# A change to a kernel

A Trainium2 kernel in raw Bass. Each change is traced through the code before it is run; then its result is given, and at the end why.

## The inputs

From the reference program:

~~~python
kernel_name = 'mk_gnn_resnorm_d1_gnn_r64_1eed80'
_drawn_inputs = setup_inputs
def setup_inputs(seed: int=0):
    np.random.seed(seed)
    _w = jnp.asarray
    def _rec_inputs():
        import jax
        import jax.numpy as jnp
        _gk = jax.random.key(seed)
        x = -0.0006008 + 1.001 * jax.random.normal(jax.random.fold_in(_gk, 1), (100000, 128), jnp.float32)
        src = jax.random.randint(jax.random.fold_in(_gk, 2), (50000,), 0, 100000, jnp.int32)
        dst = jax.random.randint(jax.random.fold_in(_gk, 3), (50000,), 0, 100000, jnp.int32)
        _o = jnp.argsort(dst, stable=True)
        src = src[_o]
        dst = dst[_o]
        edge_attr_64 = -0.000128692 + 0.999872 * jax.random.normal(jax.random.fold_in(_gk, 12), (50000, 64), jnp.float32)
        return (x, src, dst, edge_attr_64)
    x, src, dst, edge_attr_64 = _rec_inputs()
    def _L0_gnn_setup():
        import jax, jax.numpy as jnp
        import numpy as np
        N_NODES = 20000
        N_EDGES = 10000
        D_NODE = 128
        D_EDGE = 64
        D_OUT = 128
        key = jax.random.key(seed)
        ks = jax.random.split(key, 7)
        feats_node = jax.random.normal(ks[0], (N_NODES, D_NODE), dtype=jnp.float32)
        feats_edge = jax.random.normal(ks[1], (N_EDGES, D_EDGE), dtype=jnp.float32)
        Wn = 0.5 * jax.random.normal(ks[2], (D_OUT, D_NODE), dtype=jnp.float32)
        We = 0.5 * jax.random.normal(ks[3], (D_OUT, D_EDGE), dtype=jnp.float32)
        Wa = 0.5 * jax.random.normal(ks[4], (1, 3 * D_OUT), dtype=jnp.float32)
        src = jax.random.randint(ks[5], (N_EDGES,), 0, N_NODES, dtype=jnp.int32)
        dst = jax.random.randint(ks[6], (N_EDGES,), 0, N_NODES, dtype=jnp.int32)
        return {'feats_node': feats_node, 'feats_edge': feats_edge, 'Wn': Wn, 'We': We, 'Wa': Wa, 'src': src, 'dst': dst}
    _L0_gnn_all = _L0_gnn_setup()
    _L0_gnn_in = {k: v for k, v in _L0_gnn_all.items() if k in ('Wn', 'We', 'Wa')}
    del _L0_gnn_all
    return {'x': x, 'src': src, 'dst': dst, 'edge_attr_64': edge_attr_64, 'L0_gnn_Wn': _L0_gnn_in['Wn'], 'L0_gnn_We': _L0_gnn_in['We'], 'L0_gnn_Wa': _L0_gnn_in['Wa']}
def setup_inputs(seed=0):
    import zlib
    import numpy as np
    out = dict(_drawn_inputs(seed))
    spreads = {}
    factors = {}
    for name, (base, spread) in spreads.items():
        noise = np.random.default_rng([zlib.crc32(name.encode()), seed]).standard_normal(out[name].shape)
        drawn = base * np.exp(spread * noise) if base else spread * noise
        out[name] = jnp.asarray(drawn.astype(out[name].dtype))
    for name, factor in factors.items():
        out[name] = (out[name] * factor).astype(out[name].dtype)
    return out
~~~

## The kernel

This version passes the check below. Parts that the changes do not touch are left out, as marked.

~~~python
import numpy as np
import concourse.bass as bass
from concourse import mybir
from contextlib import ExitStack
fp32 = mybir.dt.float32
fp16 = mybir.dt.float16
bf16 = mybir.dt.bfloat16
i32 = mybir.dt.int32
ALU = mybir.AluOpType
ACT = mybir.ActivationFunctionType
AX = mybir.AxisListType
P = 128
RUN = 200
PAD = 256
GT = 3
GN = GT * P
UG = 2
UW = 2 * UG
# ... lines 19 to 35 stand in the diff
FAR = 1 << 20
EPS = 1e-5
SLOPE = 0.2
def gnn_layer(nc, x, src, dst, edge, Wn, We, Wa, out):
    N, D = x.shape
    E, DE = edge.shape
    NT = -(-N // P)
    LAST = N - (NT - 1) * P
    NG = -(-N // GN)
    NB = -(-NG // P)
    NU = -(-NG // UG)
    TAIL = NU - 1
    TAIL_TILES = NT - UT * TAIL
    NR = E // RUN
    assert E % RUN == 0 and E % 16 == 0 and D == P and NG == UG * TAIL + 1 and TAIL_TILES == 2
# ... lines 51 to 60 left out
    def windows(u):
        return 2 if u == TAIL else UW
    def tiles(u):
        return TAIL_TILES if u == TAIL else UT
    def groups(u):
        return 1 if u == TAIL else UG
    def group_tiles(u):
# ... lines 68 to 74 stand in the diff
    batch_of = {u: k for k, batch in enumerate(batches) for u in batch}
    subs = []
    for batch in batches:
        for a in range(batch[0], batch[-1] + 1, SUB):
            subs.append(range(a, min(a + SUB, batch[-1] + 1)))
    sub_of = {u: s for s, units in enumerate(subs) for u in units}
    AGG = {}
    for k, batch in enumerate(batches):
        for u in batch:
# ... lines 84 to 90 stand in the diff
    block_of = {u: j for j, block in enumerate(blocks) for u in block}
# ... lines 92 to 111 stand in the diff
    assert all(AGG[u] - (u + 1) < ZR and NORM[u] + 2 + LOADS - u <= XR for u in range(TAIL))
    dst_pad = nc.dram_tensor("dst_pad", (E + PAD,), i32, kind="Internal").ap()
    src_pad = nc.dram_tensor("src_pad", (E + PAD,), i32, kind="Internal").ap()
    score_pad = nc.dram_tensor("score_pad", (E + PAD,), fp32, kind="Internal").ap()
# ... lines 116 to 118 left out
    with ctx:
        def sb(name, shape, dt=fp32):
            return ctx.enter_context(nc.sbuf_tensor(name, shape, dt))
        def pb(name):
            return ctx.enter_context(nc.psum_tensor(name, [P, 512], fp32))
        def sem(name):
            return ctx.enter_context(nc.semaphore(name))
        ident = sb("ident", [P, P])
        ones = sb("ones", [P, P])
        node_iota = sb("node_iota", [P, 2 * P + 1])
# ... lines 129 to 135 left out
        zs_ring = sb("zs_ring", [P, ZR, UW, D + 1])
        PRELOAD, ROWS_AT_UNIT, EDGES_AT_UNIT = 6, 16, 19
# ... lines 138 to 196 left out
        rel_cols = sb("rel_cols", [P, NB * P, 2])
# ... lines 198 to 210 left out
        src_rows = sb("src_rows", [P, GR, UW, D])
        src_t = sb("src_t", [D, 2, UW * P])
        rel_bc = sb("rel_bc", [P, RR, UW * P], fp16)
        match = sb("match", [P, MR, 2, UW * P], bf16)
# ... lines 215 to 226 stand in the diff
        z = sb("z", [R, P])
        m_run = sb("m_run", [R, P])
        m_seg = sb("m_seg", [R, P])
        z_sub = sb("z_sub", [R, P])
        ex = sb("ex", [R, P])
        s_run = sb("s_run", [R, P])
        s_seg = sb("s_seg", [R, P])
        sum_cols = sb("sum_cols", [P, R])
        inv_cols = sb("inv_cols", [P, R])
        K = RB * UT
# ... lines 237 to 250 left out
        y_bank = [pb(f"y_bank{i}") for i in range(3)]
# ... lines 252 to 316 left out
        sums_ready = sem("sums_ready")
        softmax_cols = sem("softmax_cols")
        w_ready = sem("w_ready")
# ... lines 320 to 327 stand in the diff
        rstd_ready = sem("rstd_ready")
        var_ready = sem("var_ready")
        log_ready = sem("log_ready")
# ... lines 331 to 334 left out
        def at_least(eng, sem, value):
            if value > 0:
                eng.wait_ge(sem, value)
        def x_tiles(u, k, n=1):
            return x_tail[:, k:k + n, :] if u == TAIL else x_ring[:, u % XR, k:k + n, :]
        def x_here(eng, u):
            if u == TAIL:
# ... lines 342 to 344 left out
        def load_x(sp, u):
            if u == TAIL:
# ... lines 347 to 350 left out
            at_least(sp, x_in[u % XS], 16 * (u // XS))
# ... lines 352 to 368 left out
        def prologue_sync(sp):
# ... lines 370 to 380 left out
            for to, a in ((dst_pad, far), (src_pad, none), (score_pad, none)):
                sp.dma_start(to[E:E + PAD].rearrange("(a b) -> a b", a=1),
                             a[:, :] if to is not score_pad else a[:, :].bitcast(fp32)).then_inc(pads_out, 16)
# ... lines 384 to 409 left out
        def prologue_gpsimd(pool):
# ... lines 411 to 416 left out
            nc.gpsimd.memset(ident[:, :], 0.0).then_inc(iotas, 1)
# ... lines 418 to 444 left out
        def prologue_tensor(pe):
# ... lines 446 to 450 left out
            for bank, w, a, b in ((z_bank[1], D, wa[:, 0:1].to_broadcast([P, P]), wn[:, :]),
# ... lines 452 to 455 left out
                last = nc.tensor.matmul(bank[:, 0:w], a, b, start=True, stop=True)
            last.then_inc(weights_ps, 1)
            pe.wait_ge(weights_sb, 1)
            def edge_chunk(c):
                pe.wait_ge(edge_t_arrived[c % 2], 16 * (c // 2 + 1))
                for b in range(PAIR_BANKS):
# ... lines 462 to 465 left out
                    for k in range(pairs):
                        u = b * Q + k
                        last = nc.tensor.transpose(
                            t_bank[n % 2][:, k * P:(k + 1) * P],
                            edge_t_in[:, c % 2, 2 * u:2 * u + 2, :].rearrange("p t d -> p (t d)"), ident[:, :])
                    last.then_inc(pairs_ps, 1)
                    if n >= 1:
                        edge_dots(n - 1)
            def edge_dots(n):
                c, b = divmod(n, PAIR_BANKS)
                pe.wait_ge(pairs_sb, n + 1)
                for k in range(min(Q, CH // 2 - b * Q)):
                    at = c * CH + 2 * (b * Q + k)
                    last = nc.tensor.matmul(y_bank[2][:, at:at + 2], src_t[:, n % 2, k * P:(k + 1) * P],
                                            v_edge2[:, :], start=True, stop=True)
                last.then_inc(score_ps, 1)
            def window_cols(ready, value, rows, first_n):
                pe.wait_ge(ready, value)
                for b in range(NB):
# ... lines 485 to 487 left out
                    nc.tensor.transpose((z_bank + y_bank)[n % 3][:, 0:P], rows[:, b, :], ident[:, :]).then_inc(cols_ps, 1)
# ... lines 489 to 499 left out
        def prologue_scalar(act):
# ... lines 501 to 510 left out
            for r in range(2):
                last = nc.scalar.activation(v_edge2[r * DE:(r + 1) * DE, r:r + 1],
                                            t_bank[0][r * DE:(r + 1) * DE, 0:1], ACT.Copy)
            last.then_inc(weights_sb, 1)
# ... lines 515 to 541 left out
            nc.scalar.activation(score[:, VC * CH:EP], y_bank[2][:, 0:TC * CH], ACT.Copy).then_inc(score_ready, 1)
        def dve_edges(v, c, part):
            now = edge_v_in[:, c % 2, :, :]
            if part == 0:
                v.wait_ge(edge_v_arrived[c % 2], 16 * (c // 2 + 1))
                nc.vector.tensor_tensor(
                    now, now, v_edge[:, :].rearrange("p (t d) -> p t d", t=1).to_broadcast([P, CH, DE]),
                    ALU.mult).then_inc(edge_products, 1)
            else:
                v.wait_ge(edge_products, c + 1)
                nc.vector.tensor_reduce(score[:, c * CH:(c + 1) * CH], now, axis=AX.X, op=ALU.add).then_inc(edge_v_used, 1)
        def prologue_vector(v):
            steps = [0]
            def chain(ins):
                steps[0] += 1
                ins.then_inc(dve, 1)
# ... lines 558 to 597 left out
            nc.vector.tensor_tensor(start_1[:, :], start_f[:, :], kept_0[:, :], ALU.add).then_inc(start_ready, 1)
            chain(nc.vector.tensor_tensor(valid[:, :, :], per_slot(node_iota[:, 0:P], P), per_group(kept_0[:, :], P),
                                          ALU.is_lt))
            nc.vector.scalar_tensor_tensor(out=rel_sel[:, 0:NB, :], in0=rel_0[:, :, 0:P], scalar=1.0,
                                           in1=valid[:, :, :], op0=ALU.add, op1=ALU.mult).then_inc(rel_ready, 1)
# ... lines 603 to 607 left out
            nc.vector.tensor_tensor(same[:, :, 0, 1:P], rel_0[:, :, 1:P], rel_0[:, :, 0:P - 1], ALU.is_equal)
# ... lines 609 to 617 left out
            nc.vector.tensor_single_scalar(rel_sel[:, NB:2 * NB, :], rel_1[:, :, :], float(-P), op=ALU.add).then_inc(rel_ready, 1)
            v.wait_ge(rel_ready, 2)
            nc.vector.tensor_scalar(rel_16[:, :, 1, :], rel_sel[:, NB:2 * NB, :], 1000.0, -1.0, ALU.min, ALU.max)
            nc.vector.tensor_tensor(same[:, :, 1, 1:P], rel_1[:, :, 1:P], rel_1[:, :, 0:P - 1],
                                    ALU.is_equal).then_inc(same_ready, 1)
            chain(nc.vector.tensor_single_scalar(low[:, :, :], rel_1[:, :, :], float(P + 1), op=ALU.is_ge))
            nc.vector.scalar_tensor_tensor(out=hit[:, NB:2 * NB, :], in0=rel_1[:, :, :], scalar=float(GN + 1),
                                           in1=low[:, :, :], op0=ALU.is_lt, op1=ALU.mult)
            chain(nc.vector.tensor_tensor(desc[:, NB:2 * NB, 1:P], rel_1[:, :, 1:P], rel_1[:, :, 0:P - 1], ALU.is_lt))
            nc.vector.tensor_reduce(tally[:, 0:1], hit[:, :, :], axis=AX.XY, op=ALU.add)
            nc.vector.tensor_reduce(tally[:, 1:2], desc[:, :, :], axis=AX.XY, op=ALU.add).then_inc(tally_ready, 1)
            v.wait_ge(cols_sb, 4 * NB)
            v.wait_ge(tally_ps, 1)
            chain(nc.vector.tensor_copy(verdict[:, :], row_bank[0:1, 0:2]))
            chain(nc.vector.tensor_single_scalar(verdict[:, 1:2], verdict[:, 1:2], 0.0, op=ALU.is_equal))
# ... lines 633 to 645 stand in the diff
            return len([n for n in range(u + 1) if p_norms(n)])
        def load_rel(sp, u):
            n = groups(u)
            if u >= RR:
                sp.wait_ge(match_ready, u - RR + 1)
            rows = bass.AP(tensor=rel_rows.tensor, offset=UG * u * 2 * P, ap=[[0, P], [1, n * 2 * P]])
            sp.dma_start(rel_bc[:, u % RR, 0:n * 2 * P], rows).then_inc(rel_in[u % RR], 16)
        def load_rows(sp, k):
            n = sum(windows(u) for u in batches[k])
            at = UW * batches[k][0]
# ... lines 656 to 658 left out
        def store(sp, u):
            sp.wait_ge(normed, u + 1)
            at_least(sp, normed_v, normed_by_v(u))
            at_least(sp, normed_p, normed_by_p(u))
            if u == TAIL:
                sp.dma_start(out[u * UT * P:u * UT * P + P, :], x_tail[:, 0, :]).then_inc(tail_stored, 16)
                sp.dma_start(out[N - LAST:N, :], x_tail[0:LAST, 1, :]).then_inc(tail_stored, 16)
                return
            at_least(sp, stored[u % XS], 16 * (u // XS))
            sp.dma_start(out[u * UT * P:(u + 1) * UT * P, :].rearrange("(k p) d -> p k d", p=P),
# ... lines 669 to 676 stand in the diff
                    load_rel(sp, t + RR)
                if t < VC - VP - 2:
                    load_edge(sp, VP + 2 + t)
                for u in range(PRELOAD + 2 * t, min(PRELOAD + 2 * t + 2, ROWS_AT_UNIT)):
# ... lines 681 to 686 left out
                if t == SCORES_AT - 2:
# ... lines 688 to 696 left out
                if 0 <= t - (SCORES_AT - 2) < SPREAD:
                    for u in range(ROWS_AT_UNIT + (t - SCORES_AT + 2) * (XR - ROWS_AT_UNIT) // SPREAD,
                                   ROWS_AT_UNIT + (t - SCORES_AT + 3) * (XR - ROWS_AT_UNIT) // SPREAD):
                        load_x(sp, u)
                if t - 3 in rows_from and rows_from[t - 3] + 2 < len(batches):
                    load_rows(sp, rows_from[t - 3] + 2)
            for slot in range(XS):
                sp.wait_ge(stored[slot], 16 * len(range(slot, TAIL, XS)))
            sp.wait_ge(tail_stored, 32)
        def fast_gpsimd(pool):
            for u in range(GR, NU):
                if u == SCORES_AT:
# ... lines 709 to 711 left out
                            pool.indirect_dma_start(
                                out=win_edge[:, b, j, :], out_offset=None, in_=score_pad.rearrange("(a b) -> a b", b=1),
                                in_offset=bass.IndirectOffsetOnAxis(ap=start[:, b:b + 1], axis=0)).then_inc(win_edge_in, 16)
                pool.wait_ge(src_ps, u - GR + 1)
# ... lines 716 to 742 stand in the diff
                tile = x_tiles(u, k).rearrange("p k d -> p (k d)")
                ins = nc.gpsimd.tensor_scalar(tile, tile, rstd[:, j % 3, at:at + 1], shift[:, j % 3, at:at + 1],
                                              ALU.mult, ALU.add)
            ins.then_inc(normed_p, 1)
        def pe_src(pe, u):
            pe.wait_ge(src_in[u % GR], 16 * UW * (u // GR) + 16 * windows(u))
            at_least(pe, src_sb, u - 1)
            for w in range(windows(u)):
                last = nc.tensor.transpose(t_bank[u % 2][:, w * P:(w + 1) * P], src_rows[:, u % GR, w, :], ident[:, :])
            last.then_inc(src_ps, 1)
        def act_src(act, u):
            n = windows(u) * P
            act.wait_ge(src_ps, u + 1)
            at_least(act, zs_ps, UG * (u - 1))
            nc.scalar.activation(src_t[:, u % 2, 0:n], t_bank[u % 2][:, 0:n], ACT.Copy).then_inc(src_sb, 1)
        def pe_project(pe, u, i):
            if i == 0:
                pe.wait_ge(src_sb, u + 1)
            at_least(pe, zs_sb, UG * (u - 1) + i + 1)
            for j in range(2):
                w = 2 * i + j
                last = nc.tensor.matmul(z_bank[i][:, j * (D + 1):(j + 1) * (D + 1)], src_t[:, u % 2, w * P:(w + 1) * P],
                                        wn_v[:, :], start=True, stop=True)
            last.then_inc(zs_ps, 1)
        def act_zs(act, u, i):
            act.wait_ge(zs_ps, UG * u + i + 1)
            if i == 0 and u >= ZR:
                act.wait_ge(y_ps, UG * (u - ZR) + UG)
# ... lines 771 to 774 left out
        def dve_dot(v, u, k):
# ... lines 776 to 778 left out
            ins = nc.vector.tensor_tensor_reduce(
# ... lines 780 to 782 left out
            if k == tiles(u) - 1:
                ins.then_inc(dots_done, 1)
# ... lines 785 to 801 left out
        def dve_match(v, u, m):
            n = windows(u) * P
            if m == 0:
                v.wait_ge(rel_in[u % RR], 16 * (u // RR + 1))
                if u >= MR:
                    v.wait_ge(b_ps, u - MR + 1)
            ins = nc.vector.tensor_single_scalar(match[:, u % MR, m, 0:n], rel_bc[:, u % RR, 0:n], tile_node[:, m:m + 1],
                                                 op=ALU.is_equal)
            if m == 1:
                ins.then_inc(match_ready, 1)
        def pe_b(pe, u):
# ... lines 813 to 817 left out
            for w in range(windows(u)):
# ... lines 819 to 821 left out
                for m in here:
                    last = nc.tensor.matmul(row_bank[:, at:at + 3], match[:, u % MR, m - j, w * P:(w + 1) * P],
                                            b_three[:, s % 2, b_slot(u, GT * i + m), :],
                                            start=(m == here[0]), stop=(m == here[-1]))
            last.then_inc(b_ps, 1)
        def dve_rows(v, k, part):
# ... lines 828 to 831 left out
            if part == 0:
                v.wait_ge(b_ps, c + 1)
                nc.vector.tensor_reduce(
                    b_edge[:, 0:n], row_bank[:, 0:3 * n].rearrange("p (w t) -> p w t", t=3),
                    axis=AX.X, op=ALU.add).then_inc(b_summed, 1)
            if part == 1:
                v.wait_ge(b_summed, k + 1)
                v.wait_ge(zs_sb, UG * c + groups(c))
                at = 0
                while a + at // UW <= c:
# ... lines 842 to 845 left out
                    if full:
                        last = nc.vector.tensor_tensor(
# ... lines 848 to 850 left out
                    if w > full:
                        last = nc.vector.tensor_tensor(ab_cols[:, at + full:at + w], b_edge[:, at + full:at + w],
                                                       zs_ring[:, (u + full // UW) % ZR, 0:w - full, D], ALU.add)
                    at += UW * more
                last.then_inc(ab_ready, 1)
# ... lines 856 to 858 left out
            if part == 3:
                v.wait_ge(ab_row, k + 1)
                nc.vector.tensor_tensor(zt[0:n, :], row_bank[0:n, ROWS_COLS:ROWS_COLS + P], rows[:, P + 2:2 * P + 2],
                                        ALU.add).then_inc(rowstep, 1)
            if part == 4:
                v.wait_ge(rowstep, base + 1)
                nc.vector.scalar_tensor_tensor(out=z[0:n, :], in0=zt[0:n, :], scalar=SLOPE, in1=zt[0:n, :],
                                               op0=ALU.mult, op1=ALU.max).then_inc(rowstep, 1)
            if part == 5:
                v.wait_ge(rowstep, base + 2)
                nc.vector.tensor_tensor_scan(m_run[0:n, :], pen[0:n, 0:P], z[0:n, :], 0.0,
                                             ALU.add, ALU.max).then_inc(rowstep, 1)
            if part == 6:
                v.wait_ge(rowstep, base + 3)
                nc.vector.tensor_tensor_scan(m_seg[0:n, ::-1], pen[0:n, P:0:-1], m_run[0:n, ::-1], 0.0,
                                             ALU.add, ALU.max).then_inc(rowstep, 1)
# ... lines 875 to 877 left out
            if part == 8:
                v.wait_ge(ex_ready, k + 1)
                nc.vector.tensor_tensor_scan(s_run[0:n, :], rows[:, 0:P], ex[0:n, :], 0.0,
                                             ALU.mult, ALU.add).then_inc(rowstep, 1)
            if part == 9:
                v.wait_ge(rowstep, base + 5)
                nc.vector.tensor_tensor_scan(s_seg[0:n, ::-1], rows[:, P:0:-1], s_run[0:n, ::-1], 0.0,
                                             ALU.mult, ALU.max).then_inc(sums_ready, 1)
# ... lines 886 to 892 left out
            if part == 12:
                v.wait_ge(rowstep, base + 7)
                if k >= 4:
                    v.wait_ge(select_ready, batches[k - 4][-1] + 1)
                nc.vector.tensor_tensor(w_cols[:, k % 4, 0:n], row_bank[:, EX_COLS:EX_COLS + n], inv_cols[:, 0:n],
                                        ALU.mult).then_inc(w_ready, 1)
        def pe_ab_rows(pe, k):
            n = sum(windows(u) for u in batches[k])
            pe.wait_ge(ab_ready, k + 1)
            nc.tensor.transpose(row_bank[0:n, ROWS_COLS:ROWS_COLS + P], ab_cols[:, 0:n], ident[:, :]).then_inc(ab_row, 1)
        def act_exp(act, k):
            n = sum(windows(u) for u in batches[k])
            act.wait_ge(sub_ready, k + 1)
            nc.scalar.activation(ex[0:n, :], z_sub[0:n, :], ACT.Exp).then_inc(ex_ready, 1)
        def pe_softmax_cols(pe, k):
            n = sum(windows(u) for u in batches[k])
            pe.wait_ge(ex_ready, k + 1)
            at_least(pe, w_ready, k)
            nc.tensor.transpose(row_bank[:, EX_COLS:EX_COLS + n], ex[0:n, :], ident[0:n, 0:n])
            pe.wait_ge(sums_ready, k + 1)
            nc.tensor.transpose(row_bank[:, SUM_COLS:SUM_COLS + n], s_seg[0:n, :], ident[0:n, 0:n]).then_inc(softmax_cols, 1)
        def dve_select(v, u, w):
            k = batch_of[u]
            if w == 0:
                v.wait_ge(w_ready, k + 1)
                at_least(v, y_ps, UG * (u - SR + 1))
            g, j = UG * u + w // 2, w % 2
# ... lines 920 to 965 stand in the diff
        def dve_rstd(v, j, part):
            t = sum(tiles(u) for u in blocks[j])
            base = FINISHSTEPS * j
            even, odd = (bn6[:, j % 2, 0:t, c:c + 2] for c in (1, 4))
            mean2, moment = sums2[:, 0:t, 0], sums2[:, 0:t, 1]
            if part == 0:
                v.wait_ge(stats_done, blocks[j][-1] + 1)
                nc.vector.tensor_tensor(sums2[:, 0:t, :], even, odd, ALU.add)
                nc.vector.tensor_tensor(mean_gap[:, 0:t], even[:, :, 0], odd[:, :, 0], ALU.subtract).then_inc(finish_step, 1)
            if part == 1:
                v.wait_ge(finish_step, base + 1)
                nc.vector.scalar_tensor_tensor(out=gap_sq[:, 0:t], in0=mean_gap[:, 0:t], scalar=0.25,
                                               in1=mean_gap[:, 0:t], op0=ALU.mult, op1=ALU.mult)
                nc.vector.tensor_scalar(moment_eps[:, 0:t], moment, 1.0 / D, EPS, ALU.mult,
                                        ALU.add).then_inc(finish_step, 1)
            if part == 2:
                v.wait_ge(finish_step, base + 2)
                nc.vector.tensor_tensor(var_eps[:, 0:t], gap_sq[:, 0:t], moment_eps[:, 0:t], ALU.add).then_inc(var_ready, 1)
            if part == 3:
                v.wait_ge(root_ready, j + 1)
                nc.vector.tensor_tensor(square[:, 0:t], root[:, 0:t], root[:, 0:t], ALU.mult).then_inc(finish_step, 1)
            if part == 4:
                v.wait_ge(finish_step, base + 3)
                nc.vector.scalar_tensor_tensor(out=error[:, 0:t], in0=square[:, 0:t], scalar=-0.5,
                                               in1=var_eps[:, 0:t], op0=ALU.mult, op1=ALU.mult).then_inc(finish_step, 1)
            if part == 5:
                v.wait_ge(finish_step, base + 4)
                if j >= 3:
                    v.wait_ge(normed, blocks[j - 3][-1] + 1)
                    at_least(v, normed_v, normed_by_v(blocks[j - 3][-1]))
                    at_least(v, normed_p, normed_by_p(blocks[j - 3][-1]))
                nc.vector.scalar_tensor_tensor(out=rstd[:, j % 3, 0:t], in0=error[:, 0:t], scalar=1.5, in1=root[:, 0:t],
                                               op0=ALU.add, op1=ALU.mult).then_inc(finish_step, 1)
            if part == 6:
                v.wait_ge(finish_step, base + 5)
                nc.vector.scalar_tensor_tensor(out=shift[:, j % 3, 0:t], in0=mean2, scalar=-0.5,
                                               in1=rstd[:, j % 3, 0:t], op0=ALU.mult, op1=ALU.mult).then_inc(rstd_ready, 1)
        def act_root(act, j):
            t = sum(tiles(u) for u in blocks[j])
            act.wait_ge(var_ready, j + 1)
            nc.scalar.activation(log_var[:, 0:t], var_eps[:, 0:t], ACT.Ln).then_inc(log_ready, 1)
            act.wait_ge(log_ready, j + 1)
            nc.scalar.activation(root[:, 0:t], log_var[:, 0:t], ACT.Exp, scale=-0.5).then_inc(root_ready, 1)
        def act_norm(act, u, k):
# ... lines 1010 to 1017 stand in the diff
                                       bias=shift[:, j % 3, at:at + 1])
            if k == tiles(u) - v_norms(u) - p_norms(u) - 1:
                ins.then_inc(normed, 1)
        def dve_norm(v, u, k):
            j = block_of[u]
            if k == tiles(u) - v_norms(u):
                v.wait_ge(rstd_ready, j + 1)
            at = UT * (u - blocks[j][0]) + k
            tile = x_tiles(u, k).rearrange("p k d -> p (k d)")
            ins = nc.vector.tensor_scalar(tile, tile, rstd[:, j % 3, at:at + 1], shift[:, j % 3, at:at + 1],
                                          ALU.mult, ALU.add)
            if k == tiles(u) - 1:
                ins.then_inc(normed_v, 1)
        def fast_tensor(pe):
            for t in range(STEPS):
                u = agg_at.get(t)
                if t < NU:
# ... lines 1035 to 1037 left out
                if 0 <= t - 1 < NU:
                    for i in range(groups(t - 1)):
                        pe_project(pe, t - 1, i)
                if 0 <= t - 1 < NU and t - 1 == subs[sub_of[t - 1]][-1]:
                    for b in subs[sub_of[t - 1]]:
                        pe_b(pe, b)
                if u is not None:
                    for i in range(groups(u)):
                        pe_agg(pe, u, i)
                if t in COLS:
# ... lines 1048 to 1075 stand in the diff
        LAST_ROWS_AT = ROWS_AT[:10] + [p + 2 * PLACES for p in ROWS_AT[10:]]
        RSTD_AT = [1, 2, 3, 12, 13, 14, 15]
        LAST_RSTD_AT = [1, 2, 3, 16, 17, 18, 19]
        def fast_vector(v):
            def chains(t, at):
                for ago in range(5):
                    if t - ago in rows_from:
                        k = rows_from[t - ago]
                        places = ROWS_AT if k < len(batches) - 1 else LAST_ROWS_AT
                        if at + ago * PLACES in places:
                            dve_rows(v, k, places.index(at + ago * PLACES))
                rstd_at = RSTD_AT if t < NU else LAST_RSTD_AT
# ... lines 1088 to 1094 stand in the diff
                        dve_dot(v, t, k)
                    chains(t, 4 * k)
# ... lines 1097 to 1112 stand in the diff
                    for part in range(4):
                        dve_split(v, split, part)
                if t < VC - VP:
                    for part in range(2):
                        dve_edges(v, VP + t, part)
                if t == VC - VP - 1:
                    v.wait_ge(edge_v_used, VC)
                    v.wait_ge(edge_rest_in, 16)
                    nc.vector.tensor_tensor_reduce(out=score_junk[0:ER, :], in0=edge_rest[0:ER, :], in1=v_edge[0:ER, :],
                                                   scale=1.0, scalar=0.0, op0=ALU.mult, op1=ALU.add,
# ... lines 1123 to 1128 left out
        room = x_ring[:, 0:ROWS_AT_UNIT, :, :].rearrange("p r k d -> p (r k d)")
        used = [0]
        def part(width, dt=fp32):
            at = used[0]
            used[0] += -(-width // 8) * 8
            return room[:, at:at + width] if dt == fp32 else room[:, at:at + width].bitcast(dt)
# ... lines 1135 to 1142 left out
        products, same_dst, before, penalty, z_pen = part(D), part(P), part(P), part(P), part(P)
# ... lines 1144 to 1182 left out
        class Steps:
            def __init__(self, v, base, per_iteration):
                self.v, self.base, self.per, self.k = v, base, per_iteration, 0
            def __call__(self, ins):
                self.k += 1
                ins.then_inc(g_dve, 1)
# ... lines 1189 to 1216 left out
        def general_gpsimd(pool):
# ... lines 1218 to 1221 left out
            nc.gpsimd.memset(room[:, 0:used[0]], 0.0).then_inc(g_prep, 1)
# ... lines 1223 to 1250 left out
        def general_tensor(pe):
# ... lines 1252 to 1259 left out
            def nodes(t, rows):
                pe.wait_ge(g_mean, t + 1)
                nc.tensor.transpose(b_bank[0][:, 0:P], mean[:, :], ident[:, :]).then_inc(g_mean_ps, 1)
# ... lines 1263 to 1276 left out
        def general_vector(v):
# ... lines 1278 to 1280 left out
            def edges(t, rows):
# ... lines 1282 to 1289 left out
                nc.vector.scalar_tensor_tensor(out=z_now[:, :], in0=z_pre[:, :], scalar=SLOPE, in1=z_pre[:, :],
                                               op0=ALU.mult, op1=ALU.max).then_inc(g_z, 1)
# ... lines 1292 to 1307 left out
                nc.vector.tensor_tensor(weighted[:, 0:D], from_rows[:, :], exps[:, 0:1].to_broadcast([P, D]),
                                        ALU.mult).then_inc(g_weighted, 1)
# ... lines 1310 to 1317 left out
            def nodes(t, rows):
# ... lines 1319 to 1323 left out
                nc.vector.tensor_tensor(mean[:, :], old[:, 0:D], s_rec[:, 0:1].to_broadcast([P, D]), ALU.mult).then_inc(g_mean, 1)
# ... lines 1325 to 1329 left out
                nc.vector.tensor_scalar(var_e[:, :], aggr[:, 1:2], EPS, None, ALU.add).then_inc(g_var, 1)
                v.wait_ge(g_std, t + 1)
                step(nc.vector.reciprocal(std_inv[:, :], std[:, :]))
                nc.vector.tensor_scalar(y_out[:, :], y_now[:, :], aggr[:, 0:1], std_inv[:, 0:1], ALU.subtract,
                                        ALU.mult).then_inc(g_y, 1)
# ... lines 1335 to 1389 left out
def kernel(**inputs):
# ... lines 1391 to 1396 left out
    for name in _INS:
        a = _np.ascontiguousarray(inputs[name])
        arrays[f"in_{name}"] = a
        args.append(nc.dram_tensor(f"in_{name}", a.shape, _mybir.dt.from_np(a.dtype), kind="ExternalInput").ap())
# ... lines 1401 to 1404 left out
~~~

## The check

Each version is built for the chip and then run in the instruction-level simulator with its race detector on. The run must end, and the outputs must be finite and agree with the reference within bounds. A version can fail by a data race, a semaphore race, a deadlock, NaN or inf, wrong values, a read of memory that it has not written, or a refusal by the build. The simulator fills memory that was never written with NaN and refuses most reads of bytes that still belong to an earlier tile. The race detector takes semaphore waits and drains, with what follows from them, as order. Queue order serves between TensorE's matmuls and transposes, except in the row-tile case below; on another engine it does not order a compute instruction's write after an earlier compute instruction's read, whatever the distance. It also counts as data races, when nothing orders them, two engines on one PSUM bank and 32-partition quadrant, reads included; two matmuls from different row tiles of one tiling mode into one bank and quadrant; and two Pool instructions in which different Q7 cores both read or both write the same 16 partitions, the cores being counted from each operand's start partition. A wait on an engine's compute instruction covers its earlier compute instructions. Most reads of SBUF or PSUM bytes last written under another tensor's name are refused, padding included.

## Change 1, to the kernel above

~~~diff
--- before.py
+++ after.py
@@ -19,17 +19,16 @@
 UT = GT * UG
 GR = 4
 RR = 3
-MR = 8
+MR = 11
 SR = 3
-B = 12
-FIRST = 13
-SUB = 6
-RB = 6
+B = 9
+SUB = 9
+RB = 9
 XR = 29
-ZR = 16
+ZR = 12
 XS = 8
 LOADS = 3
-SCORES_AT = 12
+SCORES_AT = 10
 SPREAD = 6
 BIG = 1e38
 TINY = 1e-37
@@ -68,7 +67,7 @@
         return TAIL_TILES if u == TAIL else GT
     batches = []
     at = 0
-    for size in [FIRST] + [B] * 9 + [4, 6]:
+    for size in [B] * 13 + [8, 6]:
         batches.append(range(at, at + size))
         at += size
     assert at == NU
@@ -84,7 +83,7 @@
             AGG[u] = max(AGG.get(u - 1, -1) + 1, batch[-1] + 4)
     blocks = []
     at = 0
-    for size in [RB] * 20 + [4, 3, 2, 2]:
+    for size in [RB] * 13 + [4, 4, 3, 3]:
         blocks.append(range(at, at + size))
         at += size
     assert at == NU
@@ -92,20 +91,14 @@
     NORM = {}
     for block in blocks:
         for u in block:
-            NORM[u] = max(NORM.get(u - 1, -1) + 1, AGG[block[-1]] + 3)
+            last = NORM.get(u - 1, -1)
+            room = last >= NU and NORM[u - 2] < last
+            NORM[u] = max(last + (0 if room else 1), AGG[block[-1]] + 3)
     STEPS = NORM[TAIL] + 2
-    def shared(u):
-        return u != TAIL and AGG[u] >= NU + 1
-    def added(n):
-        return n % UG == UG - 1 and shared(n // UG)
-    def copies(n):
-        return len([g for g in range(n) if not added(g)])
-    def additions(n):
-        return len([g for g in range(n) if added(g)])
-    def pool_selects(u):
-        return UW // 2 if shared(u) else 0
+    norms_at = {}
+    for u, t in NORM.items():
+        norms_at.setdefault(t, []).append(u)
     agg_at = {t: u for u, t in AGG.items()}
-    norm_at = {t: u for u, t in NORM.items()}
     COLS = {batch[-1] + (2 if k < len(batches) - 1 else 4): k for k, batch in enumerate(batches)}
     rows_from = {batch[-1] + 1: k for k, batch in enumerate(batches)}
     rstd_from = {AGG[block[-1]] + 2: j for j, block in enumerate(blocks)}
@@ -215,12 +208,12 @@
         b_node = sb("b_node", [P, 2, SUB * UT])
         b_left = sb("b_left", [P, SUB * UT])
         b_three = sb("b_three", [P, 2, SUB * UT, 3], bf16)
-        b_edge = sb("b_edge", [P, FIRST * UW])
-        ab_cols = sb("ab_cols", [P, FIRST * UW])
-        w_cols = sb("w_cols", [P, 4, FIRST * UW])
+        b_edge = sb("b_edge", [P, B * UW])
+        ab_cols = sb("ab_cols", [P, B * UW])
+        w_cols = sb("w_cols", [P, 4, B * UW])
         select = sb("select", [P, SR, UW, 2 * P])
         junk = sb("junk", [P, UT, D], bf16)
-        R = FIRST * UW
+        R = B * UW
         rows_ring = sb("rows_ring", [R, 2, 2 * P + 2])
         pen = sb("pen", [R, P + 1])
         zt = sb("zt", [R, P])
@@ -320,8 +313,6 @@
         select_ready = sem("select_ready")
         y_ps = sem("y_ps")
         y_sb = sem("y_sb")
-        y_added = sem("y_added")
-        select_p = sem("select_p")
         stats_done = sem("stats_done")
         finish_step = sem("finish_step")
         FINISHSTEPS = 5
@@ -633,13 +624,13 @@
             nc.vector.scalar_tensor_tensor(out=regular[:, :], in0=verdict[:, 0:1], scalar=float(E),
                                            in1=verdict[:, 1:2], op0=ALU.is_equal, op1=ALU.mult).then_inc(verdict_ready, 1)
         def v_norms(u):
-            return 0 if u == TAIL else 3 if u in blocks[-1] else 2 if u in blocks[-2] else 0
+            if u not in blocks[-1]:
+                return 0
+            return 1 if u == TAIL else 3
         def p_norms(u):
-            if u == TAIL:
-                return 1
-            if NORM[u] < NU:
+            if NORM[u] < NU or u == TAIL:
                 return 0
-            return 3 if NORM[u] <= NU + 1 else 2 if u in blocks[-1] or u in blocks[-2] else 1
+            return 1 if u in blocks[-1] else 3
         def normed_by_v(u):
             return len([n for n in range(u + 1) if v_norms(n)])
         def normed_by_p(u):
@@ -669,8 +660,8 @@
                          x_ring[:, u % XR, :, :]).then_inc(stored[u % XS], 16)
         def fast_sync(sp):
             for t in range(STEPS):
-                if t - 1 in norm_at:
-                    store(sp, norm_at[t - 1])
+                for u in norms_at.get(t - 1, []):
+                    store(sp, u)
                 if XR <= t + LOADS < NU:
                     load_x(sp, t + LOADS)
                 if t + RR < NU:
@@ -716,27 +707,13 @@
                 for w in range(windows(u)):
                     gather(pool, u, w)
             for t in range(NU, STEPS):
-                if t + 1 in agg_at:
-                    pool_select(pool, agg_at[t + 1])
-                if t in norm_at and p_norms(norm_at[t]):
-                    pool_norm(pool, norm_at[t])
-        def pool_select(pool, u):
-            k = batch_of[u]
-            for w in range(windows(u) - pool_selects(u), windows(u)):
-                if w == windows(u) - pool_selects(u):
-                    pool.wait_ge(w_ready, k + 1)
-                    pool.wait_ge(y_ps, UG * (u - SR + 1))
-                g, j = UG * u + w // 2, w % 2
-                at = UW * (u - batches[k][0]) + w
-                ins = nc.gpsimd.tensor_scalar(select[:, u % SR, w, :], node_iota[:, 1:2 * P + 1], rel_cols[:, g, j:j + 1],
-                                              w_cols[:, k % 4, at:at + 1], ALU.is_equal, ALU.mult)
-                if w == windows(u) - 1:
-                    ins.then_inc(select_p, 1)
+                for u in norms_at.get(t, []):
+                    if p_norms(u):
+                        pool_norm(pool, u)
         def pool_norm(pool, u):
             j = block_of[u]
             pool.wait_ge(rstd_ready, j + 1)
-            pool.wait_ge(y_sb, copies(UG * u + groups(u)))
-            at_least(pool, y_added, additions(UG * u + groups(u)))
+            pool.wait_ge(y_sb, UG * u + groups(u))
             last = tiles(u) - v_norms(u)
             for k in range(last - p_norms(u), last):
                 at = UT * (u - blocks[j][0]) + k
@@ -920,46 +897,32 @@
             at = UW * (u - batches[k][0]) + w
             ins = nc.vector.tensor_scalar(select[:, u % SR, w, :], node_iota[:, 1:2 * P + 1], rel_cols[:, g, j:j + 1],
                                           w_cols[:, k % 4, at:at + 1], ALU.is_equal, ALU.mult)
-            if w == windows(u) - pool_selects(u) - 1:
+            if w == windows(u) - 1:
                 ins.then_inc(select_ready, 1)
         def pe_agg(pe, u, i):
             n = UG * u + i
             bank = y_bank[n % 3]
             last_tile = group_tiles(u) - 1
-            at_least(pe, y_sb, copies(n - 2))
-            at_least(pe, y_added, additions(n - 2))
+            at_least(pe, y_sb, n - 2)
             if i == 0:
                 pe.wait_ge(select_ready, u + 1)
-            if i == 1 and pool_selects(u):
-                pe.wait_ge(select_p, len([a for a in range(u + 1) if pool_selects(a)]))
-            if not added(n):
-                nc.tensor.matmul(bank[:, 0:group_tiles(u) * D], ident[:, :],
-                                 x_tiles(u, GT * i, group_tiles(u)).rearrange("p k d -> p (k d)"), start=True, stop=False)
+            nc.tensor.matmul(bank[:, 0:group_tiles(u) * D], ident[:, :],
+                             x_tiles(u, GT * i, group_tiles(u)).rearrange("p k d -> p (k d)"), start=True, stop=False)
             for m, j in ((0, 0), (1, 0), (1, 1), (2, 1)):
                 if m > last_tile:
                     continue
                 last = nc.tensor.matmul(bank[:, m * D:(m + 1) * D], select[:, u % SR, 2 * i + j, (m - j) * P:(m - j + 1) * P],
-                                        zs_ring[:, u % ZR, 2 * i + j, 0:D], start=added(n) and (m, j) != (1, 1),
-                                        stop=(m == last_tile and j == 1) or (added(n) and (m, j) != (1, 0)))
+                                        zs_ring[:, u % ZR, 2 * i + j, 0:D], start=False, stop=(m == last_tile and j == 1))
             last.then_inc(y_ps, 1)
         def act_y(act, u, i):
             n = UG * u + i
             act.wait_ge(y_ps, n + 1)
             nc.scalar.activation(x_tiles(u, GT * i, group_tiles(u)).rearrange("p k d -> p (k d)"),
                                  y_bank[n % 3][:, 0:group_tiles(u) * D], ACT.Copy).then_inc(y_sb, 1)
-        def dve_add(v, u, i):
-            n = UG * u + i
-            at = x_tiles(u, GT * i, group_tiles(u)).rearrange("p k d -> p (k d)")
-            v.wait_ge(y_ps, n + 1)
-            nc.vector.tensor_tensor(at, y_bank[n % 3][:, 0:group_tiles(u) * D], at, ALU.add).then_inc(y_added, 1)
         def dve_stats(v, u, k):
             j = block_of[u]
             if k % GT == 0:
-                n = UG * u + k // GT
-                if added(n):
-                    v.wait_ge(y_added, additions(n + 1))
-                else:
-                    v.wait_ge(y_sb, copies(n + 1))
+                v.wait_ge(y_sb, UG * u + k // GT + 1)
             ins = nc.vector.bn_stats(bn6[:, j % 2, UT * (u - blocks[j][0]) + k, :], x_tiles(u, k).rearrange("p k d -> p (k d)"))
             if k == tiles(u) - 1:
                 ins.then_inc(stats_done, 1)
@@ -1010,8 +973,7 @@
             j = block_of[u]
             if k == 0:
                 act.wait_ge(rstd_ready, j + 1)
-                act.wait_ge(y_sb, copies(UG * u + groups(u)))
-                at_least(act, y_added, additions(UG * u + groups(u)))
+                act.wait_ge(y_sb, UG * u + groups(u))
             at = UT * (u - blocks[j][0]) + k
             tile = x_tiles(u, k).rearrange("p k d -> p (k d)")
             ins = nc.scalar.activation(tile, tile, ACT.Identity, scale=rstd[:, j % 3, at:at + 1],
@@ -1048,28 +1010,26 @@
                     pe_softmax_cols(pe, COLS[t])
         def fast_scalar(act):
             for t in range(STEPS):
-                u, n = agg_at.get(t), norm_at.get(t)
-                norms = tiles(n) - v_norms(n) - p_norms(n) if n is not None else 0
+                u = agg_at.get(t)
+                norms = [(n, k) for n in norms_at.get(t, []) for k in range(tiles(n) - v_norms(n) - p_norms(n))]
                 if t < NU:
                     act_src(act, t)
-                if t >= NU and t in rstd_from:
-                    act_root(act, rstd_from[t])
-                for k in range(0, min(norms, 2)):
+                for n, k in norms[0:2]:
                     act_norm(act, n, k)
                 if 0 <= t - 1 < NU:
                     for i in range(groups(t - 1)):
                         act_zs(act, t - 1, i)
-                if t < NU and t in rstd_from:
+                if t in rstd_from:
                     act_root(act, rstd_from[t])
-                for k in range(2, min(norms, 4)):
+                for n, k in norms[2:4]:
                     act_norm(act, n, k)
                 if t - 1 in rows_from:
                     act_exp(act, rows_from[t - 1])
                 if u is not None:
                     act_y(act, u, 0)
-                for k in range(4, norms):
+                for n, k in norms[4:]:
                     act_norm(act, n, k)
-                if u is not None and groups(u) > 1 and not added(UG * u + 1):
+                if u is not None and groups(u) > 1:
                     act_y(act, u, 1)
         PLACES = 4 * UT
         ROWS_AT = [20, 21, 22, 27, 28, 29, 30, 31, 38, 39, 49, 50, 51]
@@ -1088,7 +1048,7 @@
                 if t in rstd_from and at in rstd_at:
                     dve_rstd(v, rstd_from[t], rstd_at.index(at))
             for t in range(STEPS):
-                sel, stat, n = agg_at.get(t + 1), agg_at.get(t - 1), norm_at.get(t)
+                sel, stat = agg_at.get(t + 1), agg_at.get(t - 1)
                 split = sub_of[t] if t < NU and t == subs[sub_of[t]][-1] else None
                 for k in range(UT):
                     if t < NU and k < tiles(t):
@@ -1097,16 +1057,15 @@
                     if t < NU and k in (2, 4):
                         dve_match(v, t, k // 2 - 1)
                     chains(t, 4 * k + 1)
-                    if sel is not None and shared(sel) and k < windows(sel) - pool_selects(sel):
+                    if sel is not None and t >= NU and k < windows(sel):
                         dve_select(v, sel, k)
-                    if stat is not None and k == GT and added(UG * stat + 1):
-                        dve_add(v, stat, 1)
                     if stat is not None and k < tiles(stat):
                         dve_stats(v, stat, k)
                     chains(t, 4 * k + 2)
-                    if n is not None and tiles(n) - v_norms(n) <= k < tiles(n):
-                        dve_norm(v, n, k)
-                    if sel is not None and not shared(sel) and 0 <= k - 2 < windows(sel):
+                    for n in norms_at.get(t, []):
+                        if tiles(n) - v_norms(n) <= k < tiles(n):
+                            dve_norm(v, n, k)
+                    if sel is not None and t < NU and 0 <= k - 2 < windows(sel):
                         dve_select(v, sel, k - 2)
                     chains(t, 4 * k + 3)
                 if split is not None:
~~~

### Trace

1. The hunks in order.
   - Constants: `MR` 8→11, `B` 12→9, `SUB` and `RB` 6→9, `ZR` 16→12, `SCORES_AT` 12→10. `FIRST` goes.
   - Batches become 13 of 9, then 8 and 6. Blocks become 13 of 9, then 4, 4, 3, 3.
   - `NORM` may put two units in one step from `NU` on. `norms_at` replaces `norm_at`.
   - `shared`, `added`, `copies`, `additions`, `pool_selects`, `y_added` and `select_p` go.
   - `b_edge`, `ab_cols`, `w_cols` and `R` shrink with `B * UW`.
   - `v_norms` and `p_norms` are redistributed. `fast_sync`, Pool, ACT and DVE loop over `norms_at`.
   - `pool_select` and `dve_add` go. `pe_agg` always starts with the identity matmul.
   - `act_root` moves behind the first two norms also for `t >= NU`.

2. Sizes. N=100000 gives NT=782, NG=261, NU=131, TAIL=130, TAIL_TILES=2. Batches sum to 117+8+6=131. Blocks sum to 117+14=131. Both asserts hold.

3. Schedule. `AGG[0]=max(0,8+4)=12`. Batch k of 9 has `batch[-1]+4 = 9k+12`, so AGG[u]=u+12. For 117 the other term is 128 against 129, and for 125 it is 134 against 137, so the formula lasts to AGG[130]=142. The assert asks 11 < 12, and holds. NORM[0]=AGG[8]+3=23, so NORM[u]=u+23 up to 108, where it is 131. The other half asks 23+2+3=28 <= 29, and holds.

4. Doubling by hand. NORM[109]: last=131, NORM[107]=130, room, so 131. Then 110 and 111 at 132, 112 and 113 at 133, 114 and 115 at 134, 116 and 117 at 135, 118 and 119 at 136, 120 at 137, 121 and 122 at 139, 123 and 124 at 140, 125 and 126 at 142, 127 at 143, 128 and 129 at 145, 130 at 146. STEPS=148, so the last store, at t=147, is issued. `rstd_from` for blocks 12 to 16 is 130, 134, 138, 141, 144: distinct, and each before its block's first norm.

5. Does `ZR`=12 let `act_zs` overwrite live rows? It waits `y_ps >= UG*(u-ZR)+UG`, which is unit u-12's aggregation at PE step u, while `act_zs(u)` sits at ACT step u+1. For u=12 that is y_ps>=2, from PE step 12. The DVE read of column D in part 1 leads to `w_ready`, select, then `y_ps`, so it is covered too. No cycle: project(u) needs zs of u-1, whose wait is on an earlier PE step. The split at the ring's end for batch 1 (slots 9..11, then 0..5) lies partly in unprinted lines; the printed `% ZR` fits.

6. Match ring. `dve_match(u)` waits `b_ps >= u-10`. u=11 needs unit 0, whose `pe_b` runs at PE step 9 with its whole sub. u=17 needs unit 6, also step 9. u=20 needs unit 9, PE step 18. All are earlier steps, so this does not lock.

7. Row chain. Batch 0 starts at step 9. Places 49 to 51 fall at step 11, places 1 to 3, and `w_ready` comes at place 3. The first select (AGG 12) is at step 11 with k=2, behind place 3. Could the early branch `t >= NU and k < windows(sel)` run ahead of its weights? Batch 13 finishes at step 127. The last batch finishes at 131+4=135 and its first select is at 136. The tail's select at t=141 takes k=0,1 and increments at w=1. The early position is safe.

8. Row bank. Different engines in one bank and quadrant must be ordered. `pe_b` consumes `b_three`, split by DVE at the end of the sub's last step, after part 12 of the former batch. Its wait lines are unprinted, but any wait on that split covers the earlier DVE reads. `pe_softmax_cols` waits `ex_ready` and `w_ready >= k`. `pe_ab_rows` waits `ab_ready`, behind part 0. Columns need 3*36=108 where 156 fitted; the column constants are unprinted.

9. Aggregation. All groups now copy through ACT, so `y_sb` counts every group. `at_least(pe, y_sb, n - 2)` frees bank n%3 after group n-3. The identity matmul has `start=True` over the group's full width, and the four others accumulate, as the PSUM page's first_mm rule asks. For the tail, m=2 is skipped and (1,1) carries stop. `y_sb` ends at 261 = UG*130+1. No wait on `y_added` or `select_p` survives in the printed lines.

10. Norm split. Units 108 to 127 give ACT 3 and Pool 3. Units 128 and 129 give ACT 2, Pool 1, DVE 3. The tail gives ACT 1, DVE 1. ACT keeps at least one tile each, so `normed` rises once per unit. For the pair 108/109 the list is k 0,1,2 then 0,1,2, and increments come in unit order. At 145 the DVE interleaves k=3,4,5 of both units, each waiting `rstd_ready`, and raises `normed_v` for 128 first. Tiles are disjoint between engines, and `rstd_ready` follows `stats_done`, so in-place writes are behind the stats reads. Pool gets no PSUM operand.

11. Does moved `act_root` lock? At 134, ACT norms units 114 and 115 of block 12, whose rstd was finished in step 130. Then it waits `var_ready` from DVE place 3, which needs only ACT's step 133 copies. At 144 no norms stand in front. `rstd` slot reuse by block 15 waits for units up to 116, normed by step 135. This closes. `sums2` is single, but part 0 waits the next block's `stats_done`, issued after part 6.

12. Stores and loads. `load_x(u)` at step u-3 follows store(u-29) at step u-5. Paired stores begin at t=132, after all x loads. The chain on `stored[u % XS]` has earlier units only.

13. `SCORES_AT`=10. SP's score block is at t=8 and Pool's score gathers come before gather 10. PE step 10 needs gather 10, and DVE part 3 of batch 0 (step 10, place 3) needs the edge scores. So SP must store the scores by t=8, in its step `VC - VP - 1`, and DVE must have finished its chunks by the end of step 8, that is VC-VP <= 9. `VC` and `VP` are unprinted. 390 edges per partition and ten ring units of 768 words from `EDGES_AT_UNIT` suggest 30-edge chunks, 13 in all, shared with TensorE and the prologue, so nine or fewer is plausible. The dots and matches of DVE steps 0 to 9 need `load_rel` up to 9 and x up to 9, all issued before t=8. PE step 9 needs only gather 9, before Pool's score wait. x units 16 to 28 are loaded at t=8 to 13, ahead of use at 16.

14. Space. `zs_ring` loses 4*4*129*4=8256 bytes and `match` gains 3*2*512*2=6144. The `SUB` buffers printed gain 432, the `RB` statistics about 2000, and the batch columns lose about 640. The net is near or below zero. Unprinted buffers might be views of the smaller ring, which cannot be settled here.

15. Weighing. No printed line yields a race, a stale slot or a cycle. The riskiest new access is the reuse of `zs_ring` twelve units on, closed by `act.wait_ge(y_ps, UG * (u - ZR) + UG)`. The remaining doubt is the earlier score point against unprinted `VC - VP`, which would show as a deadlock. The forecast is a pass.

Verdict before the run: it passes the check (chance of passing: 76 in 100).

### Result

The version passed the check. It also gave the right result on a Trainium2 chip.

## Why change 1 passed

A near version deadlocked:

~~~text
DeadlockException: Deadlock detected!
simulate(): machine quiescent with 5 timeline(s) still parked — deadlock:
  Core 0: DVE waits for an instruction of its own.
  The program has branches, so an instruction said to be still to come may never run.
  Core 0: DVE is stuck at I-15560 (EventSemaphore, just before kernel.py:996): normed_v (Sem199) is 2 and must be >= 3. DVE I-15565 (TensorScalarPtr, kernel.py:1026) would add 1, but comes 4 instructions after this wait, on the same engine; 9 more instructions would add to it.
[cut]
~~~

From that version to this one (the hunks that bear on the fault; 13 others are left out):

~~~diff
--- before.py
+++ after.py
@@ -84,5 +84,5 @@
     blocks = []
     at = 0
-    for size in [RB] * 13 + [5, 4, 3, 2]:
+    for size in [RB] * 13 + [4, 4, 3, 3]:
         blocks.append(range(at, at + size))
         at += size
@@ -92,18 +92,12 @@
     for block in blocks:
         for u in block:
-            NORM[u] = max(NORM.get(u - 1, -1) + 1, AGG[block[-1]] + 3)
+            last = NORM.get(u - 1, -1)
+            room = last >= NU and NORM[u - 2] < last
+            NORM[u] = max(last + (0 if room else 1), AGG[block[-1]] + 3)
     STEPS = NORM[TAIL] + 2
-    def shared(u):
-        return u != TAIL and AGG[u] >= NU + 1
-    def added(n):
-        return n % UG == UG - 1 and shared(n // UG)
-    def copies(n):
-        return len([g for g in range(n) if not added(g)])
-    def additions(n):
-        return len([g for g in range(n) if added(g)])
-    def pool_selects(u):
-        return UW // 2 if shared(u) else 0
+    norms_at = {}
+    for u, t in NORM.items():
+        norms_at.setdefault(t, []).append(u)
     agg_at = {t: u for u, t in AGG.items()}
-    norm_at = {t: u for u, t in NORM.items()}
     COLS = {batch[-1] + (2 if k < len(batches) - 1 else 4): k for k, batch in enumerate(batches)}
     rows_from = {batch[-1] + 1: k for k, batch in enumerate(batches)}
@@ -633,5 +625,5 @@
                                            in1=verdict[:, 1:2], op0=ALU.is_equal, op1=ALU.mult).then_inc(verdict_ready, 1)
         def v_norms(u):
-            if NORM[u] < AGG[TAIL]:
+            if u not in blocks[-1]:
                 return 0
             return 1 if u == TAIL else 3
~~~

The place most easily broken is `dve_rstd` part 5, where DVE waits for its own counter: `at_least(v, normed_v, normed_by_v(blocks[j - 3][-1]))`.

In the near version `v_norms` gave DVE three tiles (of the tail, one) wherever `NORM[u]` reached `AGG[TAIL]` = 142. With one norm per step, that begins at unit 119. Block 13 was 117 to 121, so block 16 waited for `normed_by_v(121)` = 3. Its part 5 stands in step 144 at place 18. Unit 121 is normed in the same step, and its increment follows k = 5, after that place. The message fits: `normed_v` is 2, the missing add comes 4 instructions later on the same engine, and nine more (units 122 to 130) follow. A queue stopped at a wait never reaches its own later increment; the message shows this.

Here `if u not in blocks[-1]: return 0` leaves DVE only units 128 to 130. Block 13 ends at 120, `normed_by_v(120)` is 0, and `at_least` emits no wait. The other two waits also close: paired `NORM` puts ACT's and Pool's norms of unit 120 in step 137, before block 16's chain at 144. Whether the `v_norms` line alone would cure the near version is not run.

The trace in hindsight. The forecast was right. Steps 4, 10 and 11 come nearest to deciding it: they give the right steps, split and `rstd` reuse. Step 11 tested only "`rstd` slot reuse by block 15" and left out block 16, whose wait on block 13 is where the near version stuck; step 15 named `zs_ring` as riskiest instead.

One number is false. Step 14, "the batch columns lose about 640": the printed ones lose 64 + 64 + 256 + 64 + 64 = 512 bytes, and the net still falls slightly on its estimates.

Steps 5, 8, 13 and 14 rested partly on left-out lines, and 13 guessed the chunk count. The pass settles those doubts for the check: the ring split, the row bank, the score point and the space.

To carry over. When norm work is redistributed between engines or steps are regrouped, take each wait an engine makes on its own counter, for every block including the last, and check that the needed increment is issued earlier in that engine's loop.
